# Set-up work spread through the pipeline's filling steps, the first layer norm moved to the front of each step, and separate load tracking for the FFN weights

A Trainium2 kernel in raw Bass, reviewed for correctness before it was run.

## The reference

~~~python
import numpy as np
import jax
import jax.numpy as jnp
def _softmax(x, axis=-1):
    return jax.nn.softmax(x, axis=axis)
def _gelu(x):
    return jax.nn.gelu(x, approximate=True)
def _silu(x):
    return jax.nn.silu(x)
def _sigmoid(x):
    return jax.nn.sigmoid(x)
def _layernorm(x, axis=-1, eps=1e-05):
    m = jnp.mean(x, axis=axis, keepdims=True)
    v = jnp.var(x, axis=axis, keepdims=True)
    return (x - m) / jnp.sqrt(v + eps)
def _scatter_add(tgt, idx, src, axis=0):
    return tgt.at[idx].add(src)
def _segment_sum(src, seg, n):
    return jax.ops.segment_sum(src, seg, n)
kernel_name = 'mk_xattn_ffn_d1_seqx_r8_136057'
def setup_inputs(seed: int=0):
    np.random.seed(seed)
    _w = jnp.asarray
    def _rec_inputs():
        import jax
        import jax.numpy as jnp
        _rk = jax.random.key(seed)
        x = 7.22e-05 + 1 * jax.random.normal(jax.random.fold_in(_rk, 1), (16, 128, 256), jnp.float32)
        _lenS = 128 - jax.random.randint(jax.random.fold_in(_rk, 7), (16,), 0, max(1, 128 // 4) + 1, jnp.int32)
        _lenS2 = 128 - jax.random.randint(jax.random.fold_in(_rk, 8), (16,), 0, max(1, 128 // 4) + 1, jnp.int32)
        _ctx_1024P = jax.random.normal(jax.random.fold_in(_rk, 11), (16, 16, 128), jnp.float32)
        _ctx_1024c = jax.random.dirichlet(jax.random.fold_in(_rk, 511), 0.3 * jnp.ones((16,), jnp.float32), (16, 128))
        _ctx_1024t = jnp.einsum('bsk,bkd->bsd', _ctx_1024c, _ctx_1024P)
        _ctx_1024t = _ctx_1024t * jax.lax.rsqrt(jnp.mean(jnp.square(_ctx_1024t)) + 1e-12) * 0.953939
        ctx_1024 = -1.39393e-06 + 0.999914 * (_ctx_1024t + 0.3 * jax.random.normal(jax.random.fold_in(_rk, 611), (16, 128, 128), jnp.float32))
        fside_BxSx2_0 = jax.random.uniform(jax.random.fold_in(_rk, 12), (16, 128, 2), jnp.float32, 0.0, 0.999707)
        return (x, ctx_1024, fside_BxSx2_0)
    x, ctx_1024, fside_BxSx2_0 = _rec_inputs()
    def _L0_xattn_setup():
        import jax, jax.numpy as jnp
        import numpy as np
        DIM = 256
        CTX_DIM = 128
        N_HEADS = 32
        HEAD_DIM = DIM // N_HEADS
        POS_DIM = 2
        B, N, CTXN = (2, 256, 256)
        ROPE_BASE = 10000.0
        def apply_axial_rope(x, pos):
            b, n, h, d = x.shape
            p = pos.shape[-1]
            dpa = d // p
            half = dpa // 2
            freqs = ROPE_BASE ** (-jnp.arange(half, dtype=x.dtype) / half)
            ang = pos[..., :, None] * freqs
            cos = jnp.cos(ang)[:, :, None, :, :]
            sin = jnp.sin(ang)[:, :, None, :, :]
            xr = x.reshape(b, n, h, p, half, 2)
            x1, x2 = (xr[..., 0], xr[..., 1])
            out = jnp.stack([x1 * cos - x2 * sin, x1 * sin + x2 * cos], axis=-1)
            return out.reshape(b, n, h, d)
        key = jax.random.key(seed)
        ks = jax.random.split(key, 8)
        x = jax.random.normal(ks[0], (B, N, DIM), jnp.float32)
        ctx = jax.random.normal(ks[1], (B, CTXN, CTX_DIM), jnp.float32)
        pos_map = jax.random.uniform(ks[2], (B, N, POS_DIM), jnp.float32)
        ctx_pos_map = jax.random.uniform(ks[3], (B, CTXN, POS_DIM), jnp.float32)
        Wq = jax.random.normal(ks[4], (DIM, DIM), jnp.float32) / np.sqrt(DIM)
        Wkv = jax.random.normal(ks[5], (CTX_DIM, 2 * DIM), jnp.float32) / np.sqrt(CTX_DIM)
        Wout = jax.random.normal(ks[6], (DIM, DIM), jnp.float32) / np.sqrt(DIM)
        bout = jnp.zeros((DIM,), jnp.float32)
        return {'x': x, 'ctx': ctx, 'pos_map': pos_map, 'ctx_pos_map': ctx_pos_map, 'Wq': Wq, 'Wkv': Wkv, 'Wout': Wout, 'bout': bout}
    _L0_xattn_all = _L0_xattn_setup()
    _L0_xattn_in = {k: v for k, v in _L0_xattn_all.items() if k in ('Wq', 'Wkv', 'Wout', 'bout')}
    del _L0_xattn_all
    def _L0_ffn_setup():
        import jax, jax.numpy as jnp
        import numpy as np
        BITS = 4
        SIGNED_MIN, SIGNED_MAX = (-2 ** (BITS - 1), 2 ** (BITS - 1) - 1)
        UNSIGNED_MIN, UNSIGNED_MAX = (0, 2 ** BITS - 1)
        INT32_MIN, INT32_MAX = (-2.0 ** 31, 2.0 ** 31 - 1)
        def fake_quant(x, scale, qmin, qmax):
            q = jnp.clip(jnp.round(x / scale), qmin, qmax) * scale
            return x + jax.lax.stop_gradient(q - x)
        def weight_scale(W):
            return jax.lax.stop_gradient(jnp.max(jnp.abs(W))) / SIGNED_MAX
        key = jax.random.key(seed)
        ks = jax.random.split(key, 5)
        B, S, D, F = (4, 256, 256, 1024)
        return {'x': jax.random.normal(ks[0], (B, S, D), dtype=jnp.float32), 'W1': jax.random.normal(ks[1], (F, D), dtype=jnp.float32) * 0.02, 'b1': jax.random.normal(ks[2], (F,), dtype=jnp.float32) * 0.02, 'W2': jax.random.normal(ks[3], (D, F), dtype=jnp.float32) * 0.02, 'b2': jax.random.normal(ks[4], (D,), dtype=jnp.float32) * 0.02, 's_act1': jnp.full((1,), 0.1, dtype=jnp.float32), 's_act2': jnp.full((1,), 0.1, dtype=jnp.float32)}
    _L0_ffn_all = _L0_ffn_setup()
    _L0_ffn_in = {k: v for k, v in _L0_ffn_all.items() if k in ('W1', 'b1', 'W2', 'b2', 's_act1', 's_act2')}
    del _L0_ffn_all
    return {'x': x, 'ctx_1024': ctx_1024, 'fside_BxSx2_0': fside_BxSx2_0, 'L0_xattn_Wq': _L0_xattn_in['Wq'], 'L0_xattn_Wkv': _L0_xattn_in['Wkv'], 'L0_xattn_Wout': _L0_xattn_in['Wout'], 'L0_xattn_bout': _L0_xattn_in['bout'], 'L0_ffn_W1': _L0_ffn_in['W1'], 'L0_ffn_b1': _L0_ffn_in['b1'], 'L0_ffn_W2': _L0_ffn_in['W2'], 'L0_ffn_b2': _L0_ffn_in['b2'], 'L0_ffn_s_act1': _L0_ffn_in['s_act1'], 'L0_ffn_s_act2': _L0_ffn_in['s_act2']}
def reference(x, ctx_1024, fside_BxSx2_0, L0_xattn_Wq, L0_xattn_Wkv, L0_xattn_Wout, L0_xattn_bout, L0_ffn_W1, L0_ffn_b1, L0_ffn_W2, L0_ffn_b2, L0_ffn_s_act1, L0_ffn_s_act2):
    import jax
    import jax.numpy as jnp
    def _L0_xattn_ref(x, ctx, pos_map, ctx_pos_map, Wq, Wkv, Wout, bout):
        import jax, jax.numpy as jnp
        import numpy as np
        DIM = 256
        CTX_DIM = 128
        N_HEADS = 32
        HEAD_DIM = DIM // N_HEADS
        POS_DIM = 2
        B, N, CTXN = (2, 256, 256)
        ROPE_BASE = 10000.0
        def apply_axial_rope(x, pos):
            b, n, h, d = x.shape
            p = pos.shape[-1]
            dpa = d // p
            half = dpa // 2
            freqs = ROPE_BASE ** (-jnp.arange(half, dtype=x.dtype) / half)
            ang = pos[..., :, None] * freqs
            cos = jnp.cos(ang)[:, :, None, :, :]
            sin = jnp.sin(ang)[:, :, None, :, :]
            xr = x.reshape(b, n, h, p, half, 2)
            x1, x2 = (xr[..., 0], xr[..., 1])
            out = jnp.stack([x1 * cos - x2 * sin, x1 * sin + x2 * cos], axis=-1)
            return out.reshape(b, n, h, d)
        b, n, _ = x.shape
        ctx_n = ctx.shape[1]
        q = (x @ Wq).reshape(b, n, N_HEADS, HEAD_DIM)
        k, v = jnp.split(ctx @ Wkv, 2, axis=-1)
        k = k.reshape(b, ctx_n, N_HEADS, HEAD_DIM)
        v = v.reshape(b, ctx_n, N_HEADS, HEAD_DIM)
        q = apply_axial_rope(q, pos_map)
        k = apply_axial_rope(k, ctx_pos_map)
        scale = 1.0 / np.sqrt(HEAD_DIM).astype(np.float32)
        logits = jnp.einsum('bqhd,bkhd->bhqk', q, k) * scale
        w = jax.nn.softmax(logits, axis=-1)
        attn = jnp.einsum('bhqk,bkhd->bqhd', w, v)
        attn = attn.reshape(b, n, N_HEADS * HEAD_DIM)
        return attn @ Wout + bout
    def _L0_ffn_ref(x, W1, b1, W2, b2, s_act1, s_act2):
        import jax, jax.numpy as jnp
        import numpy as np
        BITS = 4
        SIGNED_MIN, SIGNED_MAX = (-2 ** (BITS - 1), 2 ** (BITS - 1) - 1)
        UNSIGNED_MIN, UNSIGNED_MAX = (0, 2 ** BITS - 1)
        INT32_MIN, INT32_MAX = (-2.0 ** 31, 2.0 ** 31 - 1)
        def fake_quant(x, scale, qmin, qmax):
            q = jnp.clip(jnp.round(x / scale), qmin, qmax) * scale
            return x + jax.lax.stop_gradient(q - x)
        def weight_scale(W):
            return jax.lax.stop_gradient(jnp.max(jnp.abs(W))) / SIGNED_MAX
        s1 = s_act1[0]
        s2 = s_act2[0]
        x_q = fake_quant(x, s1, SIGNED_MIN, SIGNED_MAX)
        sw1 = weight_scale(W1)
        W1_q = fake_quant(W1, sw1, SIGNED_MIN, SIGNED_MAX)
        b1_q = fake_quant(b1, s1 * sw1, INT32_MIN, INT32_MAX)
        h = jnp.einsum('bsd,fd->bsf', x_q, W1_q) + b1_q
        h_q = fake_quant(jax.nn.relu(h), s2, UNSIGNED_MIN, UNSIGNED_MAX)
        sw2 = weight_scale(W2)
        W2_q = fake_quant(W2, sw2, SIGNED_MIN, SIGNED_MAX)
        b2_q = fake_quant(b2, s2 * sw2, INT32_MIN, INT32_MAX)
        out = jnp.einsum('bsf,df->bsd', h_q, W2_q) + b2_q
        return out
    x = x + _L0_xattn_ref(_layernorm(x, axis=-1), ctx_1024, fside_BxSx2_0, fside_BxSx2_0, L0_xattn_Wq, L0_xattn_Wkv, L0_xattn_Wout, L0_xattn_bout)
    x = x + _L0_ffn_ref(_layernorm(x, axis=-1), L0_ffn_W1, L0_ffn_b1, L0_ffn_W2, L0_ffn_b2, L0_ffn_s_act1, L0_ffn_s_act2)
    return x
_drawn_inputs = setup_inputs
def setup_inputs(seed=0):
    import zlib
    import numpy as np
    out = dict(_drawn_inputs(seed))
    spreads = {'L0_xattn_bout': (0.0, 0.1)}
    factors = {'L0_ffn_b1': 4.184, 'L0_ffn_b2': 3.343}
    for name, (base, spread) in spreads.items():
        noise = np.random.default_rng([zlib.crc32(name.encode()), seed]).standard_normal(out[name].shape)
        drawn = base * np.exp(spread * noise) if base else spread * noise
        out[name] = jnp.asarray(drawn.astype(out[name].dtype))
    for name, factor in factors.items():
        out[name] = (out[name] * factor).astype(out[name].dtype)
    return out
~~~

## The kernel before

This version passed the check below.

Parts that the change does not touch are left out, as marked.

~~~python
import numpy as np
import concourse.bass as bass
from concourse import mybir
from contextlib import ExitStack
F32 = mybir.dt.float32
F32R = mybir.dt.float32r
BF16 = mybir.dt.bfloat16
I16 = mybir.dt.int16
I32 = mybir.dt.int32
ALU = mybir.AluOpType
ACT = mybir.ActivationFunctionType
AX = mybir.AxisListType
BATCH, TOK, DIM, CTX, HEADS, FFN = 16, 128, 256, 128, 32, 1024
HD = DIM // HEADS
GROUPS = HEADS // 4
DC = DIM // 128
FC = FFN // 128
EPS = 1e-5
SCALE = 1.0 / float(np.sqrt(np.float32(HD)))
QMIN, QMAX, HMAX = -8.0, 7.0, 15.0
ROPE_FREQ = float(np.float32(10000.0) ** np.float32(-0.5))
TWO_PI_HI = 6.28125
TWO_PI_MID = float(np.float32(2 * np.pi - 6.28125) - np.float32(2 * np.pi - 6.28125) % np.float32(2.0 ** -21))
TWO_PI_LO = float(2 * np.pi - 6.28125 - TWO_PI_MID)
SIN_LIMIT = 3.1415925
S_NORM, S_PROJ, S_STACK, S_MAX, S_ATT, S_OUT, S_FFN = range(7)
STEPS = BATCH + S_FFN
LOOP_FROM, LOOP_TO = S_FFN + 2, BATCH
XT, SQ0, MX1, QK, SQ1, XQ, AT1, H0, H1, MX0, AT2, VV, WO, SK0, SK1, YY = range(16)
PIECES = 16
PIECE_BANK = (0, 1, 2, 0, 1, 2, 0, 2, 1, 0, 0, 2, 0, 1, 1, 2)
EXPO = 4
LAG = 2
LOADS = ((0, 1), (1, 2), (2, 4), (4, 8), (8, 16))
NEG_ROW = 96 + 3 * HD
VREG = 3
class Step:
    def __init__(self, it, s, looped, held=None):
        self.it, self.s, self.looped = it, s, looped
        self.held = {} if held is None else held
    def value(self, per_turn, at):
        return self.held.get((per_turn, at), per_turn * self.it + at)
    def hold(self, eng, stage, per, k):
# ... lines 44 to 55 left out
    def wait(self, eng, sem, stage, per, k):
        at = per * (self.s - stage) + k
        if self.looped:
            assert at > 0
            eng.wait_ge(sem, self.value(2 * per, at))
        elif at > 0:
            eng.wait_ge(sem, at)
    def wait_dma(self, eng, sems, stage, per, back=0):
        sem = sems[self.ring(stage)]
        at = per * ((self.s - stage) // 2 + 1 - back)
        if self.looped:
            assert at > 0
            eng.wait_ge(sem, self.value(per, at))
        elif at > 0:
            eng.wait_ge(sem, at)
def run_steps(eng, body, hold=None):
    for s in range(LOOP_FROM):
# ... lines 73 to 81 left out
    for s in range(LOOP_TO, STEPS):
        body(Step(0, s, False))
def bcast(ap, axis, n):
    ap = ap.unsqueeze(axis)
    shape = list(ap.shape)
    shape[axis] = n
    return ap.broadcast_to(shape)
def xattn_ffn_kernel(nc, x, ctx_in, pos, wq_d, wkv_d, wout_d, bout_d, w1_d, b1_d, w2_d, b2_d, s1_d, s2_d, out_d):
    stack = ExitStack()
    with stack:
        def sb(name, shape, dt=F32):
            return stack.enter_context(nc.sbuf_tensor(name, shape, dt))
        def sem(name):
            return stack.enter_context(nc.semaphore(name))
# ... lines 96 to 179 left out
        def bank(name):
            return stack.enter_context(nc.psum_tensor(name, [128, 512], F32))
        ps_max = [bank("ps_max0"), bank("ps_max1")]
        ps_exp = [bank("ps_exp0"), bank("ps_exp1")]
        ps_av = bank("ps_av")
        ps_misc = [bank(f"ps_misc{n}") for n in range(3)]
        loaded = sems("loaded", len(LOADS))
        c_loaded = sems("c_loaded")
        stored = sem("stored")
        early_loaded = sem("early_loaded")
        late_loaded = sem("late_loaded")
        diag_placed = [sems("diag_placed_lo"), sems("diag_placed_hi")]
        neg_placed = [sems("neg_placed_lo"), sems("neg_placed_hi")]
        id_ready = sem("id_ready")
        rope_step = sem("rope_step")
        ang_ready = sem("ang_ready")
        trig_ready = sem("trig_ready")
        wprep = sem("wprep")
        levels_ready = sem("levels_ready")
        w_scaled = sem("w_scaled")
        scales_ready = sem("scales_ready")
        bias_ready = sem("bias_ready")
        b1_cleared = sem("b1_cleared")
        wmax_ready = sem("wmax_ready")
        wmax_shared = sem("wmax_shared")
        wq_ready = sem("wq_ready")
# ... lines 206 to 259 left out
        def copy_wT(eng, n):
# ... lines 261 to 264 left out
            return eng.tensor_copy(dst, src) if eng is nc.vector else eng.copy(dst, src)
        def copy_weights(eng, bank_n):
            for n in range(bank_n, 8, 2):
                eng.wait_ge(wT_in_psum, n + 1)
# ... lines 269 to 280 left out
        def _(sp):
            def load(n):
                lo, hi = LOADS[n]
                sp.dma_start(x_all[:, lo:hi, :], x[lo:hi].rearrange("b t d -> t b d")).then_inc(loaded[n], 16)
            def load_context(st):
                r, b = st.ring(S_NORM), st.batch(S_NORM)
                st.wait(sp, xT_in_psum, S_NORM, 1, -1)
                sp.dma_start(c_in[:, r, :], ctx_in[b]).then_inc(c_loaded[r], 16)
            def place_queries(st, half):
                r = st.ring(S_STACK)
                gs = slice(4 * half, 4 * half + 4)
                st.wait(sp, q_ready, S_STACK, 2, half + 1)
                st.wait(sp, exp_scores, S_STACK, GROUPS, 4 * half + 4 - 2 * GROUPS)
                if not st.looped and half == 0 and st.s < S_STACK + 2:
                    sp.wait_ge(zeros_ready, r + 1)
                for j in range(4):
                    rows, cols = slice(32 * j, 32 * j + 32), slice(128 * j, 128 * j + 128)
                    sp.dma_start(q_diag[rows, r, gs, cols].bitcast(F32), q_comp[rows, r, gs, :].bitcast(F32))\
                      .then_inc(diag_placed[half][r], 16)
            def place_maxima(st, half, stage):
                r = st.ring(stage)
                st.wait(sp, mxT_ready, stage, 2, half + 1)
                dst = q_diag[NEG_ROW:NEG_ROW + 1, r, 4 * half:4 * half + 4, :].rearrange("o g (j t) -> o (g j) t", j=4)
                sp.dma_start(dst.bitcast(F32), mxT[:, r, half, :].bitcast(F32)).then_inc(neg_placed[half][r], 16)
            def store(st):
                st.wait(sp, y_ready, S_FFN, 1, 1)
                pair = st.value(1, (st.s - S_FFN) // 2)
                sp.dma_start(out_pairs[pair], y[:, :, :]).then_inc(stored, 16)
            def body(st):
                if st.has(S_NORM) and st.s > 0:
                    load_context(st)
                if st.has(S_ATT):
# ... lines 313 to 318 left out
                    place_queries(st, 1)
                if st.has(S_FFN) and st.ring(S_FFN) == 1:
                    store(st)
            load(0)
            load_context(Step(0, 0, False))
            for c in range(DC):
                sp.dma_start(wq[:, c, :], wq_d[128 * c:128 * c + 128, :]).then_inc(early_loaded, 16)
            sp.dma_start(wkv[:, :], wkv_d).then_inc(early_loaded, 16)
            load(1)
            sp.dma_start(w1[:, :, :], w1_d.rearrange("(c p) d -> p c d", p=128)).then_inc(late_loaded, 16)
            sp.dma_start(w2[:, :, :], w2_d.rearrange("(c p) f -> p c f", p=128)).then_inc(late_loaded, 16)
            load(2)
            late = [
                (wout[:, :, :], wout_d.rearrange("(c p) d -> p c d", p=128)),
                (bout[:, :], all_rows(bout_d)),
                (b2[:, :], all_rows(b2_d)),
                (s_act[:, 0:1], all_rows(s1_d)),
                (s_act[:, 1:2], all_rows(s2_d)),
            ]
            sp.wait_ge(b1_cleared, 1)
            late += [(b1[32 * n:32 * n + FC, :], b1_d.rearrange("(c p) -> c p", p=128)) for n in range(3)]
            for dst, src in late:
                sp.dma_start(dst, src, allow_slow_non_contiguous=True).then_inc(late_loaded, 16)
            load(3)
            load(4)
            def hold(st):
                for half in range(2):
                    st.hold(sp, S_STACK, GROUPS, 4 * half + 4 - 2 * GROUPS)
            run_steps(sp, body, hold)
            sp.wait_ge(stored, 16 * BATCH // 2)
        LATE = 16 * 10
        EARLY = 16 * 3
        POS = sem("pos_loaded")
        @block.gpsimd
        def _(pool):
            pool.memset(b1[:, :], 0.0).then_inc(b1_cleared, 1)
            pool.memset(ident[:, :], 0.0).then_inc(id_ready, 1)
            pool.wait_ge(id_ready, 1)
            pool.affine_select(out=ident[:, :], in_=ident[:, :], compare_op=ALU.not_equal, fill=1.0,
                               base=0, pattern=[[-1, 128]], channel_multiplier=1).then_inc(id_ready, 1)
# ... lines 359 to 367 left out
            def fill_strips():
                pool.memset(v_strip[:, :, :, :], 0.0).then_inc(strips_ready, 1)
                pool.wait_ge(strips_ready, 1)
                for s in range(VREG):
                    for g in range(s, GROUPS, VREG):
                        ins = pool.memset(v_strip[:, :, 4 * g:4 * g + 4, 9 * s + HD:9 * s + HD + 1], 1.0)
                ins.then_inc(strips_ready, 1)
            def norm(st):
                r = st.ring(S_NORM)
                st.wait(pool, var1_ready, S_NORM, 1, 1)
                st.wait(pool, xn_ready, S_NORM, 1, -1)
                pool.tensor_tensor(rstd1[:, r, :], var1[:, r, :], minus_half[:, :], ALU.pow).then_inc(rstd1_ready, 1)
            def rotate(st):
                r = st.ring(S_PROJ)
                st.wait(pool, rope_terms, S_PROJ, 3, 3)
# ... lines 383 to 392 left out
            def place_values(st):
                r = st.ring(S_MAX)
                st.wait(pool, v_copied, S_MAX, 1, 1)
                st.wait(pool, av_done, S_MAX, GROUPS, -GROUPS)
                if not st.looped and st.s == S_MAX:
                    pool.wait_ge(strips_ready, 2)
                for region in range(3):
# ... lines 400 to 402 left out
                    for s in range(n):
                        vals = v_comp[:, r, (h + 4 * s) * HD:(h + 4 * s + 4) * HD].rearrange("p (i d) -> p i d", d=HD)
                        nothing = bcast(zeros[:, 0:HD], 1, 4)
                        ins = pool.tensor_tensor(strips[:, s, :, 9 * s:9 * s + HD], vals, nothing, ALU.add)
                ins.then_inc(v_ready, 1)
            def residual_bias(st):
                r = st.ring(S_ATT)
                wait_loaded(pool, st, S_ATT)
                if not st.looped and st.s == S_ATT:
                    pool.wait_ge(late_loaded, LATE)
                st.wait(pool, x2_ready, S_ATT, 1, -1)
                pool.tensor_tensor(x_b[:, r, :], x_all[:, st.batch(S_ATT), :], bout[:, :], ALU.add).then_inc(x_b_ready, 1)
            def norm2(st):
                r = st.ring(S_OUT)
                st.wait(pool, var2_ready, S_OUT, 1, 1)
                st.wait(pool, xq_ready, S_OUT, 1, -1)
                pool.tensor_tensor(rstd2[:, r, :], var2[:, r, :], minus_half[:, :], ALU.pow).then_inc(rstd2_ready, 1)
            def output_bias(st):
                r = st.ring(S_OUT)
                st.wait(pool, x2_ready, S_OUT, 1, 1)
                st.wait(pool, y_ready, S_OUT, 1, -1)
                pool.tensor_tensor(x2_b[:, r, :], x2[:, r, :], b2q[:, :], ALU.add).then_inc(x2_b_ready, 1)
            def body(st):
                if not st.looped and st.s == 2:
                    pool.wait_ge(wmax_ready, 2)
                    pool.partition_all_reduce(wmax_all[:, :], wmax[:, :], 128, bass.bass_isa.ReduceOp.max)\
                        .then_inc(wmax_shared, 1)
                if not st.looped and st.s == S_OUT:
                    pool.wait_ge(bias_ready, 2)
                if st.has(S_MAX):
                    place_values(st)
                if st.has(S_ATT):
                    residual_bias(st)
                if st.has(S_PROJ):
                    rotate(st)
                    split_low(st, 0)
                if st.has(S_NORM):
                    norm(st)
                if st.has(S_PROJ):
                    split_low(st, 1)
                if not st.looped and st.s < 2:
                    clear_diagonal(st.s)
                if not st.looped and st.s == 1:
                    fill_strips()
                if st.has(S_OUT):
                    norm2(st)
                    output_bias(st)
            run_steps(pool, body)
        @block.scalar
        def _(act):
            act.dma_start(pos_sb[:, :, :], pos.rearrange("b t p -> t b p")).then_inc(POS, 16)
            act.wait_ge(id_ready, 2)
            act.copy(ident_bf[:, :], ident[:, :]).then_inc(ident_bf_ready, 1)
            act.wait_ge(ang_ready, 1)
            act.activation(trig[:, :, :], red[:, 3, :, :], ACT.Sin).then_inc(trig_ready, 1)
            def scale_weights():
                act.wait_ge(late_loaded, LATE)
                act.wait_ge(levels_ready, 1)
                for n in range(2):
                    act.activation(w_i[n][:, :], w_flat[n], ACT.Copy, scale=w_levels[:, n:n + 1]).then_inc(w_scaled, 1)
            def copy_xT(st):
                r = st.ring(S_PROJ)
                st.wait(act, xT_in_psum, S_PROJ, 1, 1)
                st.wait(act, v_in_psum, S_PROJ, 1, -1)
                act.copy(xT[:, r, :], ps_misc[PIECE_BANK[XT]][:, 0:DIM + CTX]).then_inc(xT_ready, 1)
            def split_high(st, n):
                r = st.ring(S_PROJ)
                st.wait(act, rot_ready, S_PROJ, 1, 1)
                if not st.looped and st.s == S_PROJ:
                    act.wait_ge(pads_ready, 3)
                st.wait(act, (q_in_psum, k_in_psum)[n], S_PROJ, 2, -2)
                src = bcast(rot[:, r, n * DIM:(n + 1) * DIM].rearrange("p (h d) -> p h d", d=HD), 2, 2)
                rows = (q_rows, k_rows)[n][:, r, :, :].bitcast(F32R).rearrange("p h (c d) -> p h c d", d=HD)
                act.copy(rows[:, :, 0:2, :] if n == 0 else rows[:, :, 0:3:2, :], src).then_inc(hi_ready, 1)
            def copy_v(st):
                r = st.ring(S_PROJ)
# ... lines 479 to 487 left out
            def exponentials(st, g):
                st.wait(act, exp_scores, S_ATT, GROUPS, g + 1)
                st.wait(act, av_done, S_ATT, GROUPS, g + 1 - EXPO)
                act.activation(expo[:, g % EXPO, :], ps_exp[g % 2][:, :], ACT.Exp, scale=SCALE).then_inc(exp_done, 1)
            def copy_av(st):
                r = st.ring(S_OUT)
# ... lines 494 to 506 left out
            def relu(st, half):
                r = st.ring(S_FFN)
                st.wait(act, h_in_psum, S_FFN, 2, half + 1)
                st.wait(act, hq_ready, S_FFN, 2, half - 3)
                if not st.looped and st.s == S_FFN and half == 0:
                    act.wait_ge(scales_ready, 1)
                act.activation(h_i[:, r, 4 * half:4 * half + 4, :].rearrange("p f t -> p (f t)"),
                               ps_misc[PIECE_BANK[(H0, H1)[half]]][:, :], ACT.Relu, scale=relu_scale[:, :])\
                   .then_inc(relu_done, 1)
            def body(st):
                for g in range(GROUPS):
                    if g == LAG and st.has(S_OUT):
                        copy_av(st)
                    if st.has(S_ATT):
                        exponentials(st, g)
                    if g == 0 and st.has(S_PROJ):
                        copy_xT(st)
                    if g == 2 and st.has(S_FFN):
                        copy_xqT(st)
                    if g == 3 and st.has(S_FFN):
                        relu(st, 0)
                    if g == 4 and st.has(S_PROJ):
                        split_high(st, 0)
                    if g == 4 and st.has(S_FFN):
                        relu(st, 1)
                    if g == 5 and st.has(S_OUT):
                        copy_attnT(st)
                    if g == 5 and st.has(S_PROJ):
                        copy_v(st)
                    if g == 6 and st.has(S_PROJ):
                        split_high(st, 1)
                    if g == 6 and st.has(S_STACK):
                        copy_keys(st, 0)
                    if g == 7 and st.has(S_STACK):
                        copy_keys(st, 1)
                if not st.looped and st.s == 2:
                    scale_weights()
                if not st.looped and st.s == S_ATT - 1:
                    copy_weights(act, 1)
            run_steps(act, body)
        @block.vector
        def _(dve):
            steps = [0]
            def link(ins, chain):
                steps[0] += 1
                ins.then_inc(chain, 1)
                dve.wait_ge(chain, steps[0])
            def rope_tables():
# ... lines 555 to 558 left out
                for n in range(2):
                    link(dve.tensor_scalar(turns[:, n, :], angles, 1.0 / (2 * np.pi), 0.25 * n, ALU.mult, ALU.add), rope_step)
                    link(dve.tensor_copy(red[:, 0, n, :], turns[:, n, :]), rope_step)
                    link(dve.scalar_tensor_tensor(out=red[:, 1, n, :], in0=red[:, 0, n, :], scalar=-TWO_PI_HI, in1=angles,
                                                  op0=ALU.mult, op1=ALU.add), rope_step)
                    link(dve.scalar_tensor_tensor(out=red[:, 2, n, :], in0=red[:, 0, n, :], scalar=-TWO_PI_MID,
                                                  in1=red[:, 1, n, :], op0=ALU.mult, op1=ALU.add), rope_step)
                    link(dve.scalar_tensor_tensor(out=red[:, 1, n, :], in0=red[:, 0, n, :], scalar=-TWO_PI_LO,
                                                  in1=red[:, 2, n, :], op0=ALU.mult, op1=ALU.add), rope_step)
                    link(dve.tensor_scalar(red[:, 2, n, :], red[:, 1, n, :], 0.5 * np.pi * n, SIN_LIMIT, ALU.add, ALU.min),
                         rope_step)
                    link(dve.tensor_scalar(red[:, 3, n, :], red[:, 2, n, :], -SIN_LIMIT, None, ALU.max), rope_step)
                dve.wait_ge(rope_step, steps[0])
                dve.tensor_copy(red[:, 0, 0, 0:1], red[:, 3, 0, 0:1]).then_inc(ang_ready, 1)
                dve.wait_ge(trig_ready, 1)
                sine = trig[:, 0, :].rearrange("p (b f) -> p b f", b=BATCH)
                cosine = trig[:, 1, :].rearrange("p (b f) -> p b f", b=BATCH)
                dve.tensor_copy(cos8[:, :, :, 0], cosine)
                dve.tensor_copy(cos8[:, :, :, 1], cosine)
                dve.tensor_scalar(sin_neg[:, :, :], sine, -1.0, None, ALU.mult)
                link(dve.tensor_copy(sin_pos[:, :, :], sine), rope_step)
            def weight_maxima():
                dve.wait_ge(late_loaded, LATE)
                for n in range(2):
                    dve.tensor_reduce(out=wmax[:, n:n + 1], in_=w_flat[n], axis=AX.X, op=ALU.max,
                                      apply_absolute_value=True).then_inc(wmax_ready, 1)
            def prepare_levels():
                steps[0] = 0
                dve.wait_ge(wmax_shared, 1)
                link(dve.reciprocal(r_wmax[:, :], wmax_all[:, :]), wprep)
                dve.tensor_scalar(w_levels[:, :], r_wmax[:, :], QMAX, None, ALU.mult).then_inc(levels_ready, 1)
            def clip_weights(n):
                dve.wait_ge(w_scaled, n + 1)
                dve.tensor_scalar(w_q[n][:, :], w_i[n][:, :], QMIN, QMAX, ALU.max, ALU.min).then_inc(wq_ready, 1)
            def prepare_scales():
                link(dve.reciprocal(r_act[:, :], s_act[:, :]), wprep)
                link(dve.tensor_scalar(w_scale[:, :], wmax_all[:, :], 1.0 / QMAX, None, ALU.mult), wprep)
                link(dve.tensor_tensor(h_scale[:, :], w_scale[:, :], s_act[:, :], ALU.mult), wprep)
                link(dve.reciprocal(r_h_scale[:, :], h_scale[:, :]), wprep)
                dve.tensor_tensor(relu_scale[:, :], h_scale[:, 0:1], r_act[:, 1:2], ALU.mult).then_inc(scales_ready, 1)
            def prepare_biases():
                link(dve.tensor_scalar(b2i[:, :], b2[:, :], r_h_scale[:, 1:2], None, ALU.mult), wprep)
                dve.tensor_scalar(b2q[:, :], b2i[:, :], h_scale[:, 1:2], None, ALU.mult).then_inc(bias_ready, 1)
                link(dve.tensor_scalar(b1i[:, :], b1[:, :], r_h_scale[0:96, 0:1], None, ALU.mult), wprep)
                link(dve.tensor_copy(b1f[:, 0, :], b1i[:, :]), wprep)
                for n in range(3):
                    link(dve.tensor_copy(b1_parts[:, n, :], b1f[:, n, :]), wprep)
                    if n < 2:
                        link(dve.tensor_tensor(b1f[:, n + 1, :], b1f[:, n, :], b1_parts[:, n, :], ALU.subtract), wprep)
                for n in range(3):
                    rows = slice(32 * n, 32 * n + 32)
                    dve.tensor_copy(b1_stack[rows, :], b1_parts[rows, n, :])
                link(dve.tensor_reduce(out=chunk_of_row[:, :],
                                       in_=ident[0:96, 0:96].rearrange("p (n f) -> p f n", n=3)[:, 0:FC, :],
                                       axis=AX.X, op=ALU.max), wprep)
                dve.tensor_copy(chunk_ones[:, :, :], bcast(chunk_of_row[:, :], 2, 128)).then_inc(bias_ready, 1)
            def norm1_stats(st):
                r = st.ring(S_NORM)
                wait_loaded(dve, st, S_NORM)
                dve.bn_stats(bn1[:, r, :], x_all[:, st.batch(S_NORM), :]).then_inc(ln1_step, 1)
            def norm1_moments(st):
                r = st.ring(S_NORM)
                dve.bn_aggr(mv1[:, r, :], bn1[:, r, :]).then_inc(ln1_step, 1)
                st.wait(dve, ln1_step, S_NORM, 2, 2)
                st.wait(dve, rstd1_ready, S_NORM, 1, -1)
                dve.tensor_scalar(var1[:, r, :], mv1[:, r, 1:2], EPS, None, ALU.add).then_inc(var1_ready, 1)
            def norm1(st):
                r = st.ring(S_NORM)
                st.wait(dve, rstd1_ready, S_NORM, 1, 1)
                st.wait(dve, xT_in_psum, S_NORM, 1, -1)
                dve.tensor_scalar(xn[:, r, :], x_all[:, st.batch(S_NORM), :], mv1[:, r, 0:1], rstd1[:, r, :],
                                  ALU.subtract, ALU.mult).then_inc(xn_ready, 1)
            def rope(st):
# ... lines 632 to 650 left out
            def maxima(st, g):
# ... lines 652 to 655 left out
                dve.tensor_reduce(out=mx[:, r, 4 * g:4 * g + 4],
                                  in_=ps_max[g % 2][:, :].rearrange("p (h k) -> p h k", h=4),
                                  axis=AX.X, op=ALU.max).then_inc(max_done, 1)
            def copy_maxima(st, half, stage):
                r = st.ring(stage)
# ... lines 661 to 663 left out
            def normalise(st):
# ... lines 665 to 668 left out
                for region in range(3):
# ... lines 670 to 673 left out
                    ins = dve.reciprocal(r_sum[:, r, h:h + 4 * n].rearrange("p (s i d) -> p s i d", s=n, d=1), sums)
                ins.then_inc(r_sum_ready, 1)
                st.wait(dve, r_sum_ready, S_OUT, 1, 1)
                for region in range(3):
# ... lines 678 to 683 left out
                    ins = dve.tensor_tensor(dst, vals, scale, ALU.mult)
                ins.then_inc(attn_ready, 1)
            def residual(st):
                r = st.ring(S_OUT)
# ... lines 688 to 699 left out
            def quantise_x(st):
# ... lines 701 to 707 left out
                st.wait(dve, xqT_in_psum, S_FFN, 1, -1)
                dve.tensor_scalar(xq[:, r, :], xq_i[:, r, :], QMIN, QMAX, ALU.max, ALU.min).then_inc(xq_ready, 1)
            def clip_h(st, half):
                r = st.ring(S_FFN)
                fs = slice(4 * half, 4 * half + 4)
                st.wait(dve, relu_done, S_FFN, 2, half + 1)
                st.wait(dve, y_in_psum, S_FFN, 1, -1)
                dve.tensor_scalar(hq[:, r, fs, :], h_i[:, r, fs, :], 0.0, HMAX, ALU.max, ALU.min).then_inc(hq_ready, 1)
            def output(st):
                r = st.ring(S_FFN)
                st.wait(dve, y_in_psum, S_FFN, 1, 1)
                st.wait(dve, x2_b_ready, S_FFN, 1, 1)
                st.wait_dma(dve, [stored, stored], S_FFN, 16, back=1)
                dve.scalar_tensor_tensor(out=y[:, r, :], in0=ps_misc[PIECE_BANK[YY]][:, 0:DIM], scalar=h_scale[:, 1:2],
                                         in1=x2_b[:, r, :], op0=ALU.mult, op1=ALU.add).then_inc(y_ready, 1)
            def body(st):
                for g in range(GROUPS):
                    if g == 5 and st.has(S_NORM):
                        st.wait(dve, ln1_step, S_NORM, 2, 1)
                    if g == 7 and st.has(S_OUT):
                        st.wait(dve, ln2_step, S_OUT, 2, 1)
                    if st.has(S_MAX):
                        maxima(st, g)
                    if g == 0 and st.has(S_STACK):
                        copy_queries(st, 0)
                    if g == 0 and st.has(S_FFN):
                        quantise_x(st)
                    if g == 1 and st.has(S_ATT):
                        copy_maxima(st, 1, S_ATT)
                    if g == 1 and st.has(S_PROJ):
                        rope(st)
                    if g == 2 and st.has(S_STACK):
                        copy_queries(st, 1)
                    if g == 3 and st.has(S_OUT):
                        normalise(st)
                    if g == 4 and st.has(S_NORM):
                        norm1_stats(st)
                    if g == 5 and st.has(S_NORM):
                        norm1_moments(st)
                    if g == 4 and st.has(S_MAX):
                        copy_maxima(st, 0, S_MAX)
                    if g == 5 and st.has(S_FFN):
                        clip_h(st, 0)
                    if g == 6 and st.has(S_NORM):
                        norm1(st)
                    if g == 6 and not st.looped and st.s == 0:
                        rope_tables()
                    if g == 6 and st.has(S_FFN):
                        clip_h(st, 1)
                    if g == 6 and st.has(S_OUT):
                        residual(st)
                    if g == 7 and st.has(S_OUT):
                        norm2_moments(st)
                    if g == 7 and st.has(S_FFN):
                        output(st)
                if not st.looped and st.s == 1:
                    weight_maxima()
                if not st.looped and st.s == 2:
                    prepare_levels()
                    prepare_scales()
                if not st.looped and st.s == 3:
                    for n in range(2):
                        clip_weights(n)
                    copy_weights(dve, 0)
                if not st.looped and st.s == 4:
                    prepare_biases()
            run_steps(dve, body)
        @block.tensor
        def _(pe):
            def mm(out, lhsT, rhs, start=True, stop=True, **kw):
                return pe.matmul(out, lhsT, rhs, start=start, stop=stop, skip_group_check=True, **kw)
            def transpose(out, in_, idn):
                return mm(out, in_, idn, is_transpose=True)
            emptied = {
                XT: (xT_ready, S_PROJ, 1, 1), SQ0: (q_ready, S_STACK, 2, 1), MX1: (mxT_ready, S_ATT, 2, 2),
# ... lines 783 to 788 left out
            def claim(st, piece):
                bank_n = PIECE_BANK[piece]
                for back in range(1, 2 * PIECES):
                    p = (piece - back) % PIECES
                    prev = Step(st.it, st.s + (piece - back) // PIECES, st.looped, st.held)
                    s_, stage, per, k = emptied[p]
                    if PIECE_BANK[p] == bank_n and prev.has(stage):
# ... lines 796 to 811 left out
            def project_v(st):
                ps, r = claim(st, VV), st.ring(S_PROJ)
                mm(ps[:, 0:DIM], xT[:, r, DIM:DIM + CTX], wkv[:, DIM:2 * DIM]).then_inc(v_in_psum, 1)
            def transpose_rows(st, piece, rows, in_psum, ready, half):
                ps, r = claim(st, piece), st.ring(S_STACK)
                st.wait(pe, lo_ready, S_STACK, 2, ready)
                for g in range(4):
                    h = 4 * (4 * half + g)
                    ins = transpose(ps[:, 128 * g:128 * g + 128], rows[:, r, h:h + 4, :].rearrange("p h c -> p (h c)"),
                                    ident[:, :])
                ins.then_inc(in_psum, 1)
            def scores_for_max(st, g):
                r = st.ring(S_MAX)
# ... lines 825 to 830 left out
                for i in range(4):
                    rows = slice(0, 96 if i < 3 else 128)
                    ins = mm(ps_max[g % 2][:, 128 * i:128 * i + 128], queries[rows, 128 * i:128 * i + 128], keys[rows])
                ins.then_inc(max_scores, 1)
            def transpose_maxima(st, half, stage, piece):
                ps, r = claim(st, piece), st.ring(stage)
# ... lines 837 to 844 left out
            def weigh_values(st, g, stage):
# ... lines 846 to 852 left out
                for i in range(4):
                    ins = mm(ps[32 * i:32 * i + 32, :], v_strip[:, r, 4 * g + i, :], expo[:, g % EXPO, 128 * i:128 * i + 128],
                             g % VREG == 0, g % VREG == VREG - 1 or g == GROUPS - 1)
                ins.then_inc(av_done, 1)
            def transpose_av(st):
                ps, r = claim(st, AT1), st.ring(S_OUT)
                st.wait(pe, av_copied, S_OUT, 1, 1)
                for c in range(3):
                    ins = transpose(ps[:, 128 * c:128 * c + 128], av[:, r, 128 * c:128 * c + 128], ident[:, :])
                ins.then_inc(attn_in_psum, 1)
            def transpose_attn(st):
                ps, r = claim(st, AT2), st.ring(S_OUT)
                st.wait(pe, attn_ready, S_OUT, 1, 1)
                for c in range(DC):
                    ins = transpose(ps[:, 128 * c:128 * c + 128], attn[:, r, 128 * c:128 * c + 128], ident[:, :])
                ins.then_inc(attnT_in_psum, 1)
            def project_out(st):
                ps, r = claim(st, WO), st.ring(S_OUT)
                st.wait(pe, attnT_ready, S_OUT, 1, 1)
                for c in range(DC):
                    ins = mm(ps[:, 0:DIM], attnT[:, r, 128 * c:128 * c + 128], wout[:, c, :], c == 0, c == DC - 1)
                ins.then_inc(wo_in_psum, 1)
            def transpose_xq(st):
                ps, r = claim(st, XQ), st.ring(S_FFN)
                st.wait(pe, xq_ready, S_FFN, 1, 1)
                for c in range(DC):
                    ins = transpose(ps[:, 64 * c:64 * c + 64].bitcast(BF16), xq[:, r, 128 * c:128 * c + 128],
                                    ident_bf[:, :])
                ins.then_inc(xqT_in_psum, 1)
            def hidden(st, half, piece):
                ps, r = claim(st, piece), st.ring(S_FFN)
                if not st.looped and st.s == S_FFN and half == 0:
                    pe.wait_ge(bias_ready, 2)
                mm(ps[:, :], b1_stack[:, :], chunk_ones[:, 4 * half:4 * half + 4, :].rearrange("p f t -> p (f t)"),
                   True, False)
                st.wait(pe, xqT_ready, S_FFN, 1, 1)
                for f in range(4):
                    for c in range(DC):
                        ins = mm(ps[:, 128 * f:128 * f + 128], w1T[:, c, 4 * half + f, :],
                                 xqT[:, r, 128 * c:128 * c + 128], False, c == DC - 1)
                ins.then_inc(h_in_psum, 1)
            def project_y(st):
                ps, r = claim(st, YY), st.ring(S_FFN)
                st.wait(pe, hq_ready, S_FFN, 2, 2)
                for f in range(FC):
                    ins = mm(ps[:, 0:DIM], hq[:, r, f, :], w2T[:, f, :], f == 0, f == FC - 1)
                ins.then_inc(y_in_psum, 1)
            def transpose_weights():
                for n in range(8):
# ... lines 902 to 906 left out
                    for f in range(4):
                        fc = 4 * quarter + f
                        at = fc * DIM + 128 * c if which == 0 else c * FFN + 128 * fc
                        ins = transpose(ps[:, 128 * f:128 * f + 128], w_q[which][:, at:at + 128], ident_bf[:, :])
                    ins.then_inc(wT_in_psum, 1)
                for n in range(2):
                    pe.wait_ge(wT_ready[n], 4)
# ... lines 914 to 963 left out
_INS = ['x', 'ctx_1024', 'fside_BxSx2_0', 'L0_xattn_Wq', 'L0_xattn_Wkv', 'L0_xattn_Wout', 'L0_xattn_bout',
        'L0_ffn_W1', 'L0_ffn_b1', 'L0_ffn_W2', 'L0_ffn_b2', 'L0_ffn_s_act1', 'L0_ffn_s_act2']
def kernel(**inputs):
# ... lines 967 to 972 left out
    for name in _INS:
        a = _np.ascontiguousarray(inputs[name])
        arrays[f"in_{name}_dram"] = a
        args.append(nc.dram_tensor(f"in_{name}_dram", a.shape, _mybir.dt.from_np(a.dtype), kind="ExternalInput").ap())
    args.append(nc.dram_tensor("out_dram", (BATCH, TOK, DIM), _mybir.dt.float32, kind="ExternalOutput").ap())
# ... lines 978 to 981 left out
~~~

## The change

The pipeline start is shortened by letting FFN weight preparation begin once `w1` and `w2` have landed, tracked by their own semaphore `w_loaded`, instead of after every late load. One-time work on the Vector and Scalar engines (rope tables, weight maxima, levels, scales, clipping, biases) is cut into pieces and placed in the idle group slots of steps 0 to 4. The first layer norm moves from groups 4–6 to groups 0–2, and GPSIMD runs its `norm` and `rotate` earlier in the step, so that the normalised batch and the rotated queries and keys are ready sooner.

~~~diff
--- before.py
+++ after.py
@@ -186,8 +186,9 @@
         loaded = sems("loaded", len(LOADS))
         c_loaded = sems("c_loaded")
         stored = sem("stored")
         early_loaded = sem("early_loaded")
+        w_loaded = sem("w_loaded")
         late_loaded = sem("late_loaded")
         diag_placed = [sems("diag_placed_lo"), sems("diag_placed_hi")]
         neg_placed = [sems("neg_placed_lo"), sems("neg_placed_hi")]
         id_ready = sem("id_ready")
@@ -324,10 +325,10 @@
             for c in range(DC):
                 sp.dma_start(wq[:, c, :], wq_d[128 * c:128 * c + 128, :]).then_inc(early_loaded, 16)
             sp.dma_start(wkv[:, :], wkv_d).then_inc(early_loaded, 16)
             load(1)
-            sp.dma_start(w1[:, :, :], w1_d.rearrange("(c p) d -> p c d", p=128)).then_inc(late_loaded, 16)
-            sp.dma_start(w2[:, :, :], w2_d.rearrange("(c p) f -> p c f", p=128)).then_inc(late_loaded, 16)
+            sp.dma_start(w1[:, :, :], w1_d.rearrange("(c p) d -> p c d", p=128)).then_inc(w_loaded, 16)
+            sp.dma_start(w2[:, :, :], w2_d.rearrange("(c p) f -> p c f", p=128)).then_inc(w_loaded, 16)
             load(2)
             late = [
                 (wout[:, :, :], wout_d.rearrange("(c p) d -> p c d", p=128)),
                 (bout[:, :], all_rows(bout_d)),
@@ -345,9 +346,9 @@
                 for half in range(2):
                     st.hold(sp, S_STACK, GROUPS, 4 * half + 4 - 2 * GROUPS)
             run_steps(sp, body, hold)
             sp.wait_ge(stored, 16 * BATCH // 2)
-        LATE = 16 * 10
+        LATE = 16 * 8
         EARLY = 16 * 3
         POS = sem("pos_loaded")
         @block.gpsimd
         def _(pool):
@@ -422,24 +423,24 @@
                 st.wait(pool, x2_ready, S_OUT, 1, 1)
                 st.wait(pool, y_ready, S_OUT, 1, -1)
                 pool.tensor_tensor(x2_b[:, r, :], x2[:, r, :], b2q[:, :], ALU.add).then_inc(x2_b_ready, 1)
             def body(st):
-                if not st.looped and st.s == 2:
+                if not st.looped and st.s == 3:
                     pool.wait_ge(wmax_ready, 2)
                     pool.partition_all_reduce(wmax_all[:, :], wmax[:, :], 128, bass.bass_isa.ReduceOp.max)\
                         .then_inc(wmax_shared, 1)
                 if not st.looped and st.s == S_OUT:
-                    pool.wait_ge(bias_ready, 2)
+                    pool.wait_ge(bias_ready, 3)
                 if st.has(S_MAX):
                     place_values(st)
+                if st.has(S_NORM):
+                    norm(st)
+                if st.has(S_PROJ):
+                    rotate(st)
                 if st.has(S_ATT):
                     residual_bias(st)
                 if st.has(S_PROJ):
-                    rotate(st)
                     split_low(st, 0)
-                if st.has(S_NORM):
-                    norm(st)
-                if st.has(S_PROJ):
                     split_low(st, 1)
                 if not st.looped and st.s < 2:
                     clear_diagonal(st.s)
                 if not st.looped and st.s == 1:
@@ -452,15 +453,12 @@
         def _(act):
             act.dma_start(pos_sb[:, :, :], pos.rearrange("b t p -> t b p")).then_inc(POS, 16)
             act.wait_ge(id_ready, 2)
             act.copy(ident_bf[:, :], ident[:, :]).then_inc(ident_bf_ready, 1)
-            act.wait_ge(ang_ready, 1)
-            act.activation(trig[:, :, :], red[:, 3, :, :], ACT.Sin).then_inc(trig_ready, 1)
-            def scale_weights():
-                act.wait_ge(late_loaded, LATE)
+            def scale_weights(n):
+                act.wait_ge(w_loaded, 32)
                 act.wait_ge(levels_ready, 1)
-                for n in range(2):
-                    act.activation(w_i[n][:, :], w_flat[n], ACT.Copy, scale=w_levels[:, n:n + 1]).then_inc(w_scaled, 1)
+                act.activation(w_i[n][:, :], w_flat[n], ACT.Copy, scale=w_levels[:, n:n + 1]).then_inc(w_scaled, 1)
             def copy_xT(st):
                 r = st.ring(S_PROJ)
                 st.wait(act, xT_in_psum, S_PROJ, 1, 1)
                 st.wait(act, v_in_psum, S_PROJ, 1, -1)
@@ -520,8 +518,13 @@
                     if st.has(S_ATT):
                         exponentials(st, g)
                     if g == 0 and st.has(S_PROJ):
                         copy_xT(st)
+                    if g == 0 and not st.looped and st.s == S_PROJ:
+                        act.wait_ge(ang_ready, 1)
+                        act.activation(trig[:, :, :], red[:, 3, :, :], ACT.Sin).then_inc(trig_ready, 1)
+                    if g in (1, 2) and not st.looped and st.s == 3:
+                        scale_weights(g - 1)
                     if g == 2 and st.has(S_FFN):
                         copy_xqT(st)
                     if g == 3 and st.has(S_FFN):
                         relu(st, 0)
@@ -538,10 +541,8 @@
                     if g == 6 and st.has(S_STACK):
                         copy_keys(st, 0)
                     if g == 7 and st.has(S_STACK):
                         copy_keys(st, 1)
-                if not st.looped and st.s == 2:
-                    scale_weights()
                 if not st.looped and st.s == S_ATT - 1:
                     copy_weights(act, 1)
             run_steps(act, body)
         @block.vector
@@ -569,20 +570,20 @@
                          rope_step)
                     link(dve.tensor_scalar(red[:, 3, n, :], red[:, 2, n, :], -SIN_LIMIT, None, ALU.max), rope_step)
                 dve.wait_ge(rope_step, steps[0])
                 dve.tensor_copy(red[:, 0, 0, 0:1], red[:, 3, 0, 0:1]).then_inc(ang_ready, 1)
+            def spread_tables():
                 dve.wait_ge(trig_ready, 1)
                 sine = trig[:, 0, :].rearrange("p (b f) -> p b f", b=BATCH)
                 cosine = trig[:, 1, :].rearrange("p (b f) -> p b f", b=BATCH)
                 dve.tensor_copy(cos8[:, :, :, 0], cosine)
                 dve.tensor_copy(cos8[:, :, :, 1], cosine)
                 dve.tensor_scalar(sin_neg[:, :, :], sine, -1.0, None, ALU.mult)
                 link(dve.tensor_copy(sin_pos[:, :, :], sine), rope_step)
-            def weight_maxima():
-                dve.wait_ge(late_loaded, LATE)
-                for n in range(2):
-                    dve.tensor_reduce(out=wmax[:, n:n + 1], in_=w_flat[n], axis=AX.X, op=ALU.max,
-                                      apply_absolute_value=True).then_inc(wmax_ready, 1)
+            def weight_maxima(n):
+                dve.wait_ge(w_loaded, 32)
+                dve.tensor_reduce(out=wmax[:, n:n + 1], in_=w_flat[n], axis=AX.X, op=ALU.max,
+                                  apply_absolute_value=True).then_inc(wmax_ready, 1)
             def prepare_levels():
                 steps[0] = 0
                 dve.wait_ge(wmax_shared, 1)
                 link(dve.reciprocal(r_wmax[:, :], wmax_all[:, :]), wprep)
@@ -590,25 +591,29 @@
             def clip_weights(n):
                 dve.wait_ge(w_scaled, n + 1)
                 dve.tensor_scalar(w_q[n][:, :], w_i[n][:, :], QMIN, QMAX, ALU.max, ALU.min).then_inc(wq_ready, 1)
             def prepare_scales():
+                dve.wait_ge(late_loaded, LATE)
                 link(dve.reciprocal(r_act[:, :], s_act[:, :]), wprep)
                 link(dve.tensor_scalar(w_scale[:, :], wmax_all[:, :], 1.0 / QMAX, None, ALU.mult), wprep)
                 link(dve.tensor_tensor(h_scale[:, :], w_scale[:, :], s_act[:, :], ALU.mult), wprep)
                 link(dve.reciprocal(r_h_scale[:, :], h_scale[:, :]), wprep)
                 dve.tensor_tensor(relu_scale[:, :], h_scale[:, 0:1], r_act[:, 1:2], ALU.mult).then_inc(scales_ready, 1)
-            def prepare_biases():
+            def round_b2():
                 link(dve.tensor_scalar(b2i[:, :], b2[:, :], r_h_scale[:, 1:2], None, ALU.mult), wprep)
                 dve.tensor_scalar(b2q[:, :], b2i[:, :], h_scale[:, 1:2], None, ALU.mult).then_inc(bias_ready, 1)
+            def split_b1():
                 link(dve.tensor_scalar(b1i[:, :], b1[:, :], r_h_scale[0:96, 0:1], None, ALU.mult), wprep)
                 link(dve.tensor_copy(b1f[:, 0, :], b1i[:, :]), wprep)
                 for n in range(3):
                     link(dve.tensor_copy(b1_parts[:, n, :], b1f[:, n, :]), wprep)
                     if n < 2:
                         link(dve.tensor_tensor(b1f[:, n + 1, :], b1f[:, n, :], b1_parts[:, n, :], ALU.subtract), wprep)
                 for n in range(3):
                     rows = slice(32 * n, 32 * n + 32)
-                    dve.tensor_copy(b1_stack[rows, :], b1_parts[rows, n, :])
+                    ins = dve.tensor_copy(b1_stack[rows, :], b1_parts[rows, n, :])
+                ins.then_inc(bias_ready, 1)
+            def mark_chunks():
                 link(dve.tensor_reduce(out=chunk_of_row[:, :],
                                        in_=ident[0:96, 0:96].rearrange("p (n f) -> p f n", n=3)[:, 0:FC, :],
                                        axis=AX.X, op=ALU.max), wprep)
                 dve.tensor_copy(chunk_ones[:, :, :], bcast(chunk_of_row[:, :], 2, 128)).then_inc(bias_ready, 1)
@@ -719,11 +724,33 @@
                 st.wait(dve, x2_b_ready, S_FFN, 1, 1)
                 st.wait_dma(dve, [stored, stored], S_FFN, 16, back=1)
                 dve.scalar_tensor_tensor(out=y[:, r, :], in0=ps_misc[PIECE_BANK[YY]][:, 0:DIM], scalar=h_scale[:, 1:2],
                                          in1=x2_b[:, r, :], op0=ALU.mult, op1=ALU.add).then_inc(y_ready, 1)
+            def while_filling(st, g):
+                at = (st.s, g)
+                if at == (0, 2):
+                    rope_tables()
+                elif at == (1, 3):
+                    weight_maxima(0)
+                elif at == (2, 3):
+                    weight_maxima(1)
+                elif at == (3, 0):
+                    prepare_levels()
+                elif at == (3, 2):
+                    prepare_scales()
+                elif at in ((3, 5), (3, 6)):
+                    clip_weights(g - 5)
+                elif at == (3, 7):
+                    copy_weights(dve, 0)
+                elif at == (4, 3):
+                    split_b1()
+                elif at == (4, 5):
+                    round_b2()
+                elif at == (4, 6):
+                    mark_chunks()
             def body(st):
                 for g in range(GROUPS):
-                    if g == 5 and st.has(S_NORM):
+                    if g == 1 and st.has(S_NORM):
                         st.wait(dve, ln1_step, S_NORM, 2, 1)
                     if g == 7 and st.has(S_OUT):
                         st.wait(dve, ln2_step, S_OUT, 2, 1)
                     if st.has(S_MAX):
@@ -731,47 +758,38 @@
                     if g == 0 and st.has(S_STACK):
                         copy_queries(st, 0)
                     if g == 0 and st.has(S_FFN):
                         quantise_x(st)
+                    if g == 0 and st.has(S_NORM):
+                        norm1_stats(st)
+                    if g == 1 and st.has(S_NORM):
+                        norm1_moments(st)
                     if g == 1 and st.has(S_ATT):
                         copy_maxima(st, 1, S_ATT)
+                    if g == 1 and not st.looped and st.s == S_PROJ:
+                        spread_tables()
                     if g == 1 and st.has(S_PROJ):
                         rope(st)
+                    if g == 2 and st.has(S_NORM):
+                        norm1(st)
+                    if not st.looped:
+                        while_filling(st, g)
                     if g == 2 and st.has(S_STACK):
                         copy_queries(st, 1)
                     if g == 3 and st.has(S_OUT):
                         normalise(st)
-                    if g == 4 and st.has(S_NORM):
-                        norm1_stats(st)
-                    if g == 5 and st.has(S_NORM):
-                        norm1_moments(st)
                     if g == 4 and st.has(S_MAX):
                         copy_maxima(st, 0, S_MAX)
                     if g == 5 and st.has(S_FFN):
                         clip_h(st, 0)
-                    if g == 6 and st.has(S_NORM):
-                        norm1(st)
-                    if g == 6 and not st.looped and st.s == 0:
-                        rope_tables()
                     if g == 6 and st.has(S_FFN):
                         clip_h(st, 1)
                     if g == 6 and st.has(S_OUT):
                         residual(st)
                     if g == 7 and st.has(S_OUT):
                         norm2_moments(st)
                     if g == 7 and st.has(S_FFN):
                         output(st)
-                if not st.looped and st.s == 1:
-                    weight_maxima()
-                if not st.looped and st.s == 2:
-                    prepare_levels()
-                    prepare_scales()
-                if not st.looped and st.s == 3:
-                    for n in range(2):
-                        clip_weights(n)
-                    copy_weights(dve, 0)
-                if not st.looped and st.s == 4:
-                    prepare_biases()
             run_steps(dve, body)
         @block.tensor
         def _(pe):
             def mm(out, lhsT, rhs, start=True, stop=True, **kw):
@@ -881,9 +899,9 @@
                 ins.then_inc(xqT_in_psum, 1)
             def hidden(st, half, piece):
                 ps, r = claim(st, piece), st.ring(S_FFN)
                 if not st.looped and st.s == S_FFN and half == 0:
-                    pe.wait_ge(bias_ready, 2)
+                    pe.wait_ge(bias_ready, 3)
                 mm(ps[:, :], b1_stack[:, :], chunk_ones[:, 4 * half:4 * half + 4, :].rearrange("p f t -> p (f t)"),
                    True, False)
                 st.wait(pe, xqT_ready, S_FFN, 1, 1)
                 for f in range(4):
~~~

## The check

The check is the build for the chip, then a run in the instruction-level simulator with its race detector on. The run must end, and the outputs must be finite and agree with the reference within bounds. The ways it can end:

A. it passes
B. a data race: two accesses to the same memory (SBUF, PSUM or DRAM) that nothing orders, a PSUM bank conflict among them
C. a semaphore race: a wait that different increments can meet, or an increment or clear that is not ordered with a wait and can change what the wait sees
D. deadlock or hang: instructions wait on each other for ever, whether the build finds the cycle, the simulator stops, or the run times out
E. NaN or inf turns up in an output or on the way
F. wrong values: finite, but they differ from the reference by more than the check allows
G. a read of memory that was never written or still holds another tile's data, or an access out of bounds
H. the build refuses the kernel: no space, an operand or instruction that the hardware rules do not allow, or a check of the builder such as low-precision accumulation
I. the chip stops the program with an error

## The review, before the run

The main risk is a cycle of waits, since several blocking points moved. Lost implicit ordering comes next, then semaphore totals.

**Load counts.** `w_loaded` gets two DMAs, 32 in all, and both readers wait for 32. `late_loaded` keeps wout, bout, b2, two scales and three b1 copies. That is 8 × 16 = 128, which equals `LATE`. Every wait shown is for the full total, so a partial DMA count cannot satisfy one.

**Readers that lost the old late wait.** ACT now reads only `w_flat` and `w_levels`, guarded by `w_loaded` and `levels_ready`. DVE first touches `s_act`, `b1` and `b2` at or after (3,2), behind `dve.wait_ge(late_loaded, LATE)`. Pool still waits before reading `bout`. PE reads `wout` at step 5 behind `attnT_ready`, which descends from DVE work in step 5. That is ordered even without a direct wait.

**Weight chain.** The increments of `wmax_ready` come at DVE (1,3) and (2,3).
- Pool waits for 2 at the head of step 3; DVE waits for `wmax_shared` at (3,0).
- Pool reaches step 3 once `split_low` of step 2 ends. That needs ACT's step-2 `split_high`, and nothing from DVE step 3.
- ACT (3,1) and (3,2) then wait for `levels_ready`, and DVE (3,5) and (3,6) wait for `w_scaled` 1 and 2.
- `copy_weights(dve, 0)` at (3,7) stays after `maxima` of group 7, its old relative place.
- No cycle.

**Rope tables.** DVE (0,2) raises `ang_ready`. ACT waits for it at step 1 after `copy_xT`, which needs `xn` of batch 0. DVE waits for `trig_ready` at (1,1), immediately before `rope`. The counter `steps[0]` is continuous on `rope_step` across the two halves. It is reset at (3,0), after the last visible use. The `wprep` links stay monotonic through step 4.

**Biases.** There are three increments of `bias_ready`: `split_b1`, `round_b2`, `mark_chunks`. Both waits now ask for 3. Pool's wait at step 5 needs DVE (4,6), which does not need Pool step 5. Only the last `b1_stack` copy signals, an idiom already used in `normalise` and `fill_strips`.

**Layer norm moved; the place of least trust.** DVE now blocks at group 2 on `rstd1_ready`, and Pool's `norm` sits behind `place_values`.
- That function waits for `av_done` of 8(s−3)−8 = 8(s−4), meaning all of batch s−5.
- With `LAG = 2`, the last two groups of that batch appear to be weighed by PE early in step s, from exponentials of step s−1.
- The work around those groups needs DVE groups 0 and 1 or step s−1: `max_done`, SQ0 emptied by `copy_queries` half 0, MX1 emptied by `copy_maxima`, QK emptied by `rope`.
- All of these precede `norm1` in DVE order. PE's body is not shown, so its exact interleaving is inferred.

Pool's `rotate` follows `norm`, which needs DVE's `norm1_moments`, issued before `rope`. `residual_bias` waits for x2 of an earlier step. Neither closes a cycle.

**Reuse of two-deep rings.**
- `xn[r]`: `xT_in_psum` ≥ s−1 covers batch s−2.
- `var1[r]`: `rstd1_ready` ≥ s−1.
- `rstd1[r]`: `xn_ready` ≥ s−1.
- `bn1` and `mv1`: the `ln1_step` waits 2s+1 and 2s+2 moved with the code. The earlier `norm1` read is ordered through `rope` in step s−1.
- `x_b`: its wait is unchanged.

**Loop and tail.** The new special cases are guarded by `not st.looped` and by steps 0 to 4. Looped waits keep their values. After step 15 the `has(S_NORM)` guard skips the norm and its `ln1_step` wait.

**PSUM, shapes, numerics.** No instruction changes its operands, dtype or bank. PSUM readers on DVE keep their relative order. The arithmetic is identical, and rounding b2 after splitting b1 has no dependency either way. One more semaphore is the only new resource.

Remaining doubt lies in the unseen lines: PE's body, `rope`, and any aliasing of buffers.

A 0.90, B 0.03, C 0.01, D 0.03, E 0.005, F 0.01, G 0.005, H 0.005, I 0.005

Forecast: A.

## The result

The version passed the check.

## Why

The run passed. Where lines are left out, the account below rests on that pass and not on reading.

**Load totals.** `w_loaded` is raised by two DMAs, 32 in all, and every reader waits for 32. `late_loaded` keeps five loads plus three copies of b1, so 8 × 16 = 128, matching `LATE = 16 * 8`. Had `LATE` stayed at 160, the Vector engine would have stopped for ever in `prepare_scales` at step 3. Had `weight_maxima(0)` waited for only 16, increments from both transfers could have met the wait: the Trainium skill, page "DMA: Bandwidth & Descriptors", says that with two DMAs in flight on one semaphore a partial count does not show which data has landed.

**The all-reduce in step 3.** The code order in a step is as follows. On the Vector engine `norm1(st)` at group 2 stands before `while_filling(st, g)` at group 2 and before `weight_maxima(1)` at (2, 3). On GPSIMD the `wmax_ready` wait heads the body, before `norm(st)`.

Had the condition stayed at `st.s == 2`, GPSIMD would have waited at the head of step 2 for the second `wmax_ready`. That increment stands behind the Vector engine's `norm1` of step 2, which waits for the third `rstd1_ready`. GPSIMD raises it only in `norm` of step 2, behind its own wait. That is a closed cycle. With `st.s == 3` both maxima lie wholly in earlier Vector steps.

**Levels, scaling, clipping.** `prepare_levels` at (3, 0) waits for the all-reduce. ACT scales at groups 1 and 2 of step 3 behind `levels_ready`. The Vector engine clips at groups 5 and 6 behind `w_scaled` 1 and 2. Each wait points to earlier work.

**Rope tables.** `ang_ready` rises in step 0. ACT runs Sin in step 1 after `copy_xT`, and `spread_tables` waits for `trig_ready` directly before `rope`. Splitting the function mattered. An unsplit version at (0, 2) would have waited for a Sin that ACT issues only after `copy_xT` at its step 1. That copy needs `xn` of batch 0, already issued by then, so this alone closes no cycle in the lines shown; it would stall step 0.

**Three bias signals.** `split_b1`, `round_b2` and `mark_chunks` signal in that order, and both waits ask for 3. With the old 2, the wait in `hidden` could have been met before `mark_chunks` wrote `chunk_ones`, and that read would have rested on other waits, such as `attn_ready` of step 5, which the Vector engine raises after `mark_chunks`.

**The moved layer norm.** The wait `st.wait(dve, ln1_step, S_NORM, 2, 1)` moved to group 1 together with `norm1_moments`. Left at group 5, it would no longer have stood between `bn_stats` and `bn_aggr` on `bn1`. On GPSIMD `norm` now precedes both `split_low` calls, so `norm1` at group 2 does not depend on ACT's `split_high` of the same step at groups 4 and 6. It still sits behind `place_values`, which waits for `av_done`.

**Not settled.** PE's body, `rope` and the buffer declarations are left out. That the `av_done` increments which `place_values` waits for do not depend on Vector work behind `norm1` of the same step is shown only by the run ending. No time is shown, so a shorter start is not demonstrated. The variants named above were not run.

## On a chip

The pass does not show how DMA completion and engine timing fall on silicon; the full-count waits on `w_loaded` and `late_loaded` follow the rule on the skill page about DMA semaphores. The three `b1_stack` copies raise one signal on the last of them, so the earlier two rest on the Vector engine finishing in order; the skill pages call that engine's queue strict FIFO, but no chip run is shown.

## The review in hindsight

The forecast was right. Two steps decided it: counting the loads on each semaphore against 32 and 128, and placing each moved wait after the work that feeds it, engine by engine.

It named the moved layer norm as the place of least trust and said that PE's interleaving was inferred; the run closed that point, the shown lines do not.

One thin spot: it showed that the all-reduce at the head of step 3 closes no cycle, but did not say that leaving it at step 2 would have deadlocked against `norm1` at group 2. With `weight_maxima(1)` now at (2, 3), that is the reason the step number had to move with the layer norm while the wait stays at the head of the body.

## What to carry to other kernels

When blocking work moves earlier on one engine, list what now stands in front of it on the engine that feeds it, and check which of those waits must move as well; here the all-reduce, whose wait heads GPSIMD's body, had to go one step later once the second `wmax_ready` stood behind the Vector engine's wait on `rstd1_ready` at group 2. When a semaphore is split or a signal added, recount every wait on both the old and the new one: 160 became 128 plus 32, and 2 became 3. For several DMAs in flight together on one semaphore, wait only for the full total.
